# Filling the unused rows of the second layer's DRAM slot table from the normalised-row buffer in two parts, in place of a dedicated zero row and id table

A Trainium2 kernel in raw Bass, reviewed for correctness before it was run.

## The reference

~~~python
import numpy as np
import jax
import jax.numpy as jnp
def _softmax(x, axis=-1):
    return jax.nn.softmax(x, axis=axis)
def _gelu(x):
    return jax.nn.gelu(x, approximate=True)
def _silu(x):
    return jax.nn.silu(x)
def _sigmoid(x):
    return jax.nn.sigmoid(x)
def _layernorm(x, axis=-1, eps=1e-05):
    m = jnp.mean(x, axis=axis, keepdims=True)
    v = jnp.var(x, axis=axis, keepdims=True)
    return (x - m) / jnp.sqrt(v + eps)
def _scatter_add(tgt, idx, src, axis=0):
    return tgt.at[idx].add(src)
def _segment_sum(src, seg, n):
    return jax.ops.segment_sum(src, seg, n)
kernel_name = 'mk_seq_preln_d1_jaxref_r8_396c38'
def setup_inputs(seed: int=0):
    np.random.seed(seed)
    _w = jnp.asarray
    def _L0_attn_setup():
        import jax, jax.numpy as jnp
        import numpy as np
        D = 128
        I = 256
        NH = 4
        DH = I // NH
        QKB = 4
        NQK = I // QKB
        E = 8
        TOPK = 2
        B = 4
        S = 256
        LN_EPS = 1e-05
        CELL_EPS = 1e-06
        def _layernorm(x, w):
            mu = jnp.mean(x, -1, keepdims=True)
            var = jnp.mean(jnp.square(x - mu), -1, keepdims=True)
            return (x - mu) * jax.lax.rsqrt(var + LN_EPS) * w
        def _headwise(x, w):
            h = x.reshape(-1, NQK, QKB)
            return jnp.einsum('tnb,nob->tno', h, w).reshape(-1, I)
        def _expert(x, ln_w, w_up, conv_w, conv_b, q_w, k_w, v_w, ig_w, ig_b, on_w, skip_w, w_down):
            xn = _layernorm(x, ln_w)
            up = xn @ w_up
            x_m, z = (up[:, :I], up[:, I:])
            conv = x_m * conv_w[:, -1] + conv_b
            conv_act = conv * jax.nn.sigmoid(conv)
            q = _headwise(conv_act, q_w)
            k = _headwise(conv_act, k_w)
            v = _headwise(x_m, v_w)
            ig = jnp.concatenate([q, k, v], -1) @ ig_w + ig_b
            qh = q.reshape(-1, NH, DH)
            kh = k.reshape(-1, NH, DH)
            vh = v.reshape(-1, NH, DH)
            qk = jnp.sum(qh * kh, -1) * DH ** (-0.5)
            normalizer = jnp.maximum(jnp.abs(qk), jnp.exp(-ig))
            h = (qk / (normalizer + CELL_EPS))[..., None] * vh
            mu = jnp.mean(h, -1, keepdims=True)
            var = jnp.mean(jnp.square(h - mu), -1, keepdims=True)
            hn = ((h - mu) * jax.lax.rsqrt(var + LN_EPS)).reshape(-1, I) * on_w
            hs = (hn + skip_w * conv_act) * jax.nn.silu(z)
            return x + hs @ w_down
        def _reference_tuple_inner(hidden_states, gate_w, ln_w, w_up, conv_w, conv_b, q_w, k_w, v_w, ig_w, ig_b, fg_w, fg_b, on_w, skip_w, w_down):
            Bz, Sq, Dm = hidden_states.shape
            flat = hidden_states.reshape(-1, Dm)
            router_logits = flat @ gate_w
            rw = jax.nn.softmax(router_logits, -1)
            top_w, top_i = jax.lax.top_k(rw, TOPK)
            top_w = top_w / jnp.sum(top_w, -1, keepdims=True)
            out = jnp.zeros_like(flat)
            for e in range(E):
                we = jnp.sum(jnp.where(top_i == e, top_w, 0.0), -1)
                ye = _expert(flat, ln_w[e], w_up[e], conv_w[e], conv_b[e], q_w[e], k_w[e], v_w[e], ig_w[e], ig_b[e], on_w[e], skip_w[e], w_down[e])
                out = out + we[:, None] * ye
            return (out.reshape(Bz, Sq, Dm), router_logits)
        key = jax.random.key(seed)
        ks = jax.random.split(key, 12)
        rn = lambda k, sh, sc=0.02: jax.random.normal(k, sh, dtype=jnp.float32) * sc
        return {'hidden_states': jax.random.normal(ks[0], (B, S, D), jnp.float32), 'gate_w': rn(ks[1], (D, E)), 'ln_w': jnp.ones((E, D), jnp.float32), 'w_up': rn(ks[2], (E, D, 2 * I)), 'conv_w': rn(ks[3], (E, I, 4), 0.1), 'conv_b': jnp.zeros((E, I), jnp.float32), 'q_w': rn(ks[4], (E, NQK, QKB, QKB), 0.3), 'k_w': rn(ks[5], (E, NQK, QKB, QKB), 0.3), 'v_w': rn(ks[6], (E, NQK, QKB, QKB), 0.3), 'ig_w': rn(ks[7], (E, 3 * I, NH)), 'ig_b': jnp.zeros((E, NH), jnp.float32), 'fg_w': rn(ks[8], (E, 3 * I, NH)), 'fg_b': jnp.zeros((E, NH), jnp.float32), 'on_w': jnp.ones((E, I), jnp.float32), 'skip_w': jnp.ones((E, I), jnp.float32), 'w_down': rn(ks[9], (E, I, D))}
    _L0_attn_in = _L0_attn_setup()
    def _L0_ffn_setup():
        import jax, jax.numpy as jnp
        import numpy as np
        TOP_K = 2
        key = jax.random.key(seed)
        k0, k1, k2, k3, k4 = jax.random.split(key, 5)
        B, S, D, H, E = (4, 256, 128, 256, 8)
        x = jax.random.normal(k0, (B, S, D), dtype=jnp.float32)
        router_w = jax.random.normal(k1, (E, D), dtype=jnp.float32) * D ** (-0.5)
        w_gate = jax.random.normal(k2, (E, D, H), dtype=jnp.float32) * D ** (-0.5)
        w_up = jax.random.normal(k3, (E, D, H), dtype=jnp.float32) * D ** (-0.5)
        w_down = jax.random.normal(k4, (E, H, D), dtype=jnp.float32) * H ** (-0.5)
        return {'x': x, 'router_w': router_w, 'w_gate': w_gate, 'w_up': w_up, 'w_down': w_down}
    _L0_ffn_in = _L0_ffn_setup()
    _d = {'L0_attn_hidden_states': _L0_attn_in['hidden_states'], 'L0_attn_gate_w': _L0_attn_in['gate_w'], 'L0_attn_ln_w': _L0_attn_in['ln_w'], 'L0_attn_w_up': _L0_attn_in['w_up'], 'L0_attn_conv_w': _L0_attn_in['conv_w'], 'L0_attn_conv_b': _L0_attn_in['conv_b'], 'L0_attn_q_w': _L0_attn_in['q_w'], 'L0_attn_k_w': _L0_attn_in['k_w'], 'L0_attn_v_w': _L0_attn_in['v_w'], 'L0_attn_ig_w': _L0_attn_in['ig_w'], 'L0_attn_ig_b': _L0_attn_in['ig_b'], 'L0_attn_fg_w': _L0_attn_in['fg_w'], 'L0_attn_fg_b': _L0_attn_in['fg_b'], 'L0_attn_on_w': _L0_attn_in['on_w'], 'L0_attn_skip_w': _L0_attn_in['skip_w'], 'L0_attn_w_down': _L0_attn_in['w_down'], 'L0_ffn_router_w': _L0_ffn_in['router_w'], 'L0_ffn_w_gate': _L0_ffn_in['w_gate'], 'L0_ffn_w_up': _L0_ffn_in['w_up'], 'L0_ffn_w_down': _L0_ffn_in['w_down']}
    _x0 = _d['L0_attn_hidden_states']
    _d['L0_attn_hidden_states'] = jax.random.normal(jax.random.fold_in(jax.random.key(seed), 1), (8, 256, 128), dtype=_x0.dtype)
    del _x0
    return _d
def reference(L0_attn_hidden_states, L0_attn_gate_w, L0_attn_ln_w, L0_attn_w_up, L0_attn_conv_w, L0_attn_conv_b, L0_attn_q_w, L0_attn_k_w, L0_attn_v_w, L0_attn_ig_w, L0_attn_ig_b, L0_attn_fg_w, L0_attn_fg_b, L0_attn_on_w, L0_attn_skip_w, L0_attn_w_down, L0_ffn_router_w, L0_ffn_w_gate, L0_ffn_w_up, L0_ffn_w_down):
    def _L0_attn_ref(hidden_states, gate_w, ln_w, w_up, conv_w, conv_b, q_w, k_w, v_w, ig_w, ig_b, fg_w, fg_b, on_w, skip_w, w_down):
        import jax, jax.numpy as jnp
        import numpy as np
        D = 128
        I = 256
        NH = 4
        DH = I // NH
        QKB = 4
        NQK = I // QKB
        E = 8
        TOPK = 2
        B = 4
        S = 256
        LN_EPS = 1e-05
        CELL_EPS = 1e-06
        def _layernorm(x, w):
            mu = jnp.mean(x, -1, keepdims=True)
            var = jnp.mean(jnp.square(x - mu), -1, keepdims=True)
            return (x - mu) * jax.lax.rsqrt(var + LN_EPS) * w
        def _headwise(x, w):
            h = x.reshape(-1, NQK, QKB)
            return jnp.einsum('tnb,nob->tno', h, w).reshape(-1, I)
        def _expert(x, ln_w, w_up, conv_w, conv_b, q_w, k_w, v_w, ig_w, ig_b, on_w, skip_w, w_down):
            xn = _layernorm(x, ln_w)
            up = xn @ w_up
            x_m, z = (up[:, :I], up[:, I:])
            conv = x_m * conv_w[:, -1] + conv_b
            conv_act = conv * jax.nn.sigmoid(conv)
            q = _headwise(conv_act, q_w)
            k = _headwise(conv_act, k_w)
            v = _headwise(x_m, v_w)
            ig = jnp.concatenate([q, k, v], -1) @ ig_w + ig_b
            qh = q.reshape(-1, NH, DH)
            kh = k.reshape(-1, NH, DH)
            vh = v.reshape(-1, NH, DH)
            qk = jnp.sum(qh * kh, -1) * DH ** (-0.5)
            normalizer = jnp.maximum(jnp.abs(qk), jnp.exp(-ig))
            h = (qk / (normalizer + CELL_EPS))[..., None] * vh
            mu = jnp.mean(h, -1, keepdims=True)
            var = jnp.mean(jnp.square(h - mu), -1, keepdims=True)
            hn = ((h - mu) * jax.lax.rsqrt(var + LN_EPS)).reshape(-1, I) * on_w
            hs = (hn + skip_w * conv_act) * jax.nn.silu(z)
            return x + hs @ w_down
        def _reference_tuple_inner(hidden_states, gate_w, ln_w, w_up, conv_w, conv_b, q_w, k_w, v_w, ig_w, ig_b, fg_w, fg_b, on_w, skip_w, w_down):
            Bz, Sq, Dm = hidden_states.shape
            flat = hidden_states.reshape(-1, Dm)
            router_logits = flat @ gate_w
            rw = jax.nn.softmax(router_logits, -1)
            top_w, top_i = jax.lax.top_k(rw, TOPK)
            top_w = top_w / jnp.sum(top_w, -1, keepdims=True)
            out = jnp.zeros_like(flat)
            for e in range(E):
                we = jnp.sum(jnp.where(top_i == e, top_w, 0.0), -1)
                ye = _expert(flat, ln_w[e], w_up[e], conv_w[e], conv_b[e], q_w[e], k_w[e], v_w[e], ig_w[e], ig_b[e], on_w[e], skip_w[e], w_down[e])
                out = out + we[:, None] * ye
            return (out.reshape(Bz, Sq, Dm), router_logits)
        return _reference_tuple_inner(hidden_states, gate_w, ln_w, w_up, conv_w, conv_b, q_w, k_w, v_w, ig_w, ig_b, fg_w, fg_b, on_w, skip_w, w_down)[0]
    def _L0_ffn_ref(x, router_w, w_gate, w_up, w_down):
        import jax, jax.numpy as jnp
        import numpy as np
        TOP_K = 2
        B, S, D = x.shape
        E = router_w.shape[0]
        xt = x.reshape(-1, D)
        logits = xt @ router_w.T
        topk_vals, topk_idx = jax.lax.top_k(logits, TOP_K)
        g = jax.nn.sigmoid(topk_vals)
        g = g / (g.sum(axis=-1, keepdims=True) + 1e-10)
        out = jnp.zeros_like(xt)
        for e in range(E):
            ge = jnp.sum(jnp.where(topk_idx == e, g, jnp.zeros_like(g)), axis=-1)
            h = jax.nn.silu(xt @ w_gate[e]) * (xt @ w_up[e])
            out = out + ge[:, None] * (h @ w_down[e])
        return out.reshape(B, S, D)
    x = L0_attn_hidden_states
    x = x + _L0_attn_ref(_layernorm(x, axis=-1), L0_attn_gate_w, L0_attn_ln_w, L0_attn_w_up, L0_attn_conv_w, L0_attn_conv_b, L0_attn_q_w, L0_attn_k_w, L0_attn_v_w, L0_attn_ig_w, L0_attn_ig_b, L0_attn_fg_w, L0_attn_fg_b, L0_attn_on_w, L0_attn_skip_w, L0_attn_w_down)
    x = x + _L0_ffn_ref(_layernorm(x, axis=-1), L0_ffn_router_w, L0_ffn_w_gate, L0_ffn_w_up, L0_ffn_w_down)
    return x
_drawn_inputs = setup_inputs
def setup_inputs(seed=0):
    import zlib
    import numpy as np
    out = dict(_drawn_inputs(seed))
    spreads = {'L0_attn_ln_w': (1.0, 0.6),
     'L0_attn_conv_b': (0.0, 0.8),
     'L0_attn_ig_b': (0.0, 2.0),
     'L0_attn_fg_b': (0.0, 0.1),
     'L0_attn_on_w': (1.0, 0.6),
     'L0_attn_skip_w': (1.0, 0.6)}
    factors = {'L0_attn_gate_w': 8.0,
     'L0_attn_w_up': 8.0,
     'L0_attn_conv_w': 8.0,
     'L0_attn_q_w': 8.0,
     'L0_attn_k_w': 8.0,
     'L0_attn_v_w': 8.0,
     'L0_attn_ig_w': 8.0,
     'L0_attn_w_down': 8.0}
    for name, (base, spread) in spreads.items():
        noise = np.random.default_rng([zlib.crc32(name.encode()), seed]).standard_normal(out[name].shape)
        drawn = base * np.exp(spread * noise) if base else spread * noise
        out[name] = jnp.asarray(drawn.astype(out[name].dtype))
    for name, factor in factors.items():
        out[name] = (out[name] * factor).astype(out[name].dtype)
    return out
~~~

## The kernel before

This version passed the check below.

Parts that the change does not touch are left out, as marked.

~~~python
from contextlib import ExitStack
import concourse.bass as bass
from concourse import mybir
ALU = mybir.AluOpType
ACT = mybir.ActivationFunctionType
F32 = mybir.dt.float32
BF16 = mybir.dt.bfloat16
I32 = mybir.dt.int32
U32 = mybir.dt.uint32
AXX = mybir.AxisListType.X
P = 128
NTOK, D = 2048, 128
TT = NTOK // P
E, TOPK = 8, 2
I = 256
CH = I // P
NH, QB = 4, 4
DH = I // NH
NB = P // QB
TS = 256
HV = TS // P
NA = (TOPK * NTOK + E * (P - 1)) // P
NBIG = TOPK * NTOK // TS
NSM = NA - HV * NBIG
NT = NBIG + NSM
LAST = (NBIG - 1) * TS - (NBIG * TS + NSM * P)
DN = TT // 4
LNT = (NT, (TOPK * (NTOK - DN * P) + E * (P - 1)) // P)
FROM = (0, DN)
WAYS = (1, 4)
RG, RB, RY = 4, 4, 3
PAIRS = TOPK * NTOK
EPS = 1e-5
CELL_EPS = 1e-6
EXP_MAX = 85.0
assert LNT[1] <= NA <= P and P * 2 * TT == PAIRS and NSM == E - 1
WC, WZ, KQ, WV = 0, I, 2 * I, 3 * I
GX, GC = 4 * I, 4 * I + NH
CB, SK, ON = GC + CH * NH, GC + CH * NH + CH, GC + CH * NH + 2 * CH
IB = ON + CH
REC = IB + NH
K, CELL_QK = 7, 5
R2I, R2G, R2H, R2Y = 12, 2, 3, 4
N2 = LNT[1]
GATE, UP, DOWN, REC2 = 0, I, 2 * I, 2 * I + CH * D
def at_least(eng, sem, value):
    if not isinstance(value, int) or value > 0:
        eng.wait_ge(sem, value)
def program(nc, hidden, gate_w, ln_w, w_up, conv_w, conv_b, q_w, k_w, v_w, ig_w, ig_b, on_w,
            skip_w, w_down, router_w, f_gate, f_up, f_down, out):
    with ExitStack() as ctx:
        def sb(name, shape, dt=F32):
            return ctx.enter_context(nc.sbuf_tensor(name, shape, dt))
        def sem(name):
            return ctx.enter_context(nc.semaphore(name))
        psum = ctx.enter_context(nc.psum_tensor("psum", [P, 8, 512], F32))
        bank = [psum[:, i, :] for i in range(8)]
        xrows = nc.dram_tensor("xrows", [NTOK, D], F32, kind="Internal").ap()
        xslots = nc.dram_tensor("xslots", [N2 * P, D + 1], F32, kind="Internal").ap()
        yrows = [nc.dram_tensor(f"yrows{l}", [PAIRS + NA * P, D], F32, kind="Internal").ap() for l in range(2)]
        ident = sb("ident", [P, P])
        lower = sb("lower", [P, P], BF16)
        ones = sb("ones", [P, P], BF16)
        iota_p = sb("iota_p", [P, P], BF16)
        iota_a = sb("iota_a", [P, NA])
        part = sb("part", [P, 1])
        pairno = sb("pairno", [P, TT * TOPK])
        spare = sb("spare", [P, NA])
        ekey = sb("ekey", [P, E])
        tilecut = sb("tilecut", [P, NTOK // P])
        upto = sb("upto", [P, E, E])
        tileno = sb("tileno", [P, LNT[1] + 1])
        blockmask = sb("blockmask", [P, NB])
        headmask = sb("headmask", [P, 2])
        centre = sb("centre", [P, P])
        headsum = sb("headsum", [P, CH, NH])
        neghalf = sb("neghalf", [P, TT])
        x = sb("x", [P, TT, D])
        x1 = sb("x1", [P, TT, D + 1])
        pid = sb("pid", [P, TOPK, TT], I32)
        fid = sb("fid", [P, N2], U32)
        zrow = sb("zrow", [P, D])
        xn = sb("xn", [P, TT, D])
        xres = x
        x1T = sb("x1T", [P, TT, P])
        bn = sb("bn", [P, TT, 6])
        mv = sb("mv", [P, TT, 2])
        veps = sb("veps", [P, 2, TT])
        rstd = sb("rstd", [P, 2, TT])
        nmean = sb("nmean", [P, TT])
        shift = sb("shift", [P, 2, TT])
        lg = sb("lg", [P, TT, E])
        key = sb("key", [P, TT, E])
        top = sb("top", [P, TT, TOPK])
        kmax = sb("kmax", [P, TT])
        pick = sb("pick", [P, TT, TOPK, E])
        picked = sb("picked", [P, TT + 1, E], BF16)
        cmpn = sb("cmpn", [P, E, NTOK // P])
        cmp8 = sb("cmp8", [P, 2, E, E])
        units = sb("units", [P, 2, E])
# ... lines 101 to 111 left out
        slot = sb("slot", [P, TT * TOPK])
        sloti = sb("sloti", [P, TT * TOPK], I32)
        loi = sb("loi", [P, TT * TOPK], I32)
        hii = sb("hii", [P, TT * TOPK], I32)
        lof = sb("lof", [P, TT * TOPK])
        hif = sb("hif", [P, TT * TOPK])
        slotu = sb("slotu", [P, TT * TOPK], U32)
        cmpj = sb("cmpj", [1, LNT[1] + 1, E])
        ej = sb("ej", [1, LNT[1] + 1])
        expert = [sb(f"expert{l}", [1, LNT[l] + 1], I32) for l in range(2)]
        onehot = sb("onehot", [P, TT * TOPK, P], BF16)
        rhs32 = sb("rhs32", [P, TT * TOPK * 3 * NA // 2])
# ... lines 124 to 126 left out
        unused = sb("unused", [P, NA])
        pairi = sb("pairi", [P, NA], U32)
        gidx = [sb("gidx", [P, NA], U32)]
        sidx = [sb("sidx", [P, NA], U32)]
        ex = sb("ex", [P, TT, TOPK])
        den = sb("den", [P, TT, TOPK])
# ... lines 133 to 154 left out
        wbuf = blocks[:].rearrange("p m n -> p (m n)")
        rbuf = wbuf[:, 0:RB * REC].rearrange("p (b n) -> p b n", b=RB)
        wdbuf = wbuf[:, RB * REC:RB * (REC + CH * D)].rearrange("p (b c d) -> p b c d", b=RB, c=CH)
        xg = sb("xg", [P, RG, HV, D])
        yx = sb("yx", [P, RY, 2, TS])
# ... lines 160 to 199 left out
        s_rstd = [sem(f"rstd_ready{l}") for l in range(2)]
        s_x1 = [sem(f"normed_ready{l}") for l in range(2)]
        s_xn = sem("xn_ready")
        s_used, s_paired = sem("used_ready"), sem("paired_ready")
# ... lines 204 to 225 left out
        s_scat = [[sem(f"scattered{l}{b}") for b in range(n)] for l, n in ((0, RY),)]
        s_wbuf = [[sem(f"weights_in{l}{b}") for b in range(n)] for l, n in ((0, RB),)]
        s_wdbuf = [sem(f"wdown_in{b}") for b in range(RB)]
        s_gi = [sem(f"gi_copied{l}") for l in range(1)]
        s_xtp = [sem(f"xT_psum{l}") for l in range(2)]
# ... lines 231 to 242 left out
        s_g, s_thg, s_gg, s_hh, s_htp, s_hts = (sem(n) for n in (
            "gate_up_psum", "tanh_gate", "gated", "ffn_h", "hT_psum", "hT_copied"))
        s_fid, s_fill, s_slot, s_id1 = (sem(n) for n in ("fill_ids_ready", "slots_filled", "slots_ready", "pair_ids_ready"))
        s_disp, s_rows2 = sem("rows_dispatched"), sem("second_rows_copied")
        s_dg, s_dth, s_dgg, s_dhh, s_dy, s_dacc = (sem(n) for n in (
# ... lines 248 to 257 left out
        PC, Z, A, YX = bank[0], bank[1], bank[6], bank[7]
        VP = [psum[:, 2 + 2 * b:4 + 2 * b, :] for b in range(2)]
        VC = [t[:, :, 0:I] for t in VP]
        VT = VC
        IG = [t[:, :, I:I + NH] for t in VP]
        QK = [t[:, :, I + 8:I + 8 + NH] for t in VP]
        Y, XT = YX[:, 0:TS], YX[:, TS:2 * TS]
# ... lines 265 to 278 left out
        def dense_set(n):
            return 1 if n >= CH * (E - 1) else n % 2
        def tile1(j):
            return 0 <= j < NT
        def halves(j):
            return HV if j < NBIG else 1
        def unit(j):
            return HV * j if j < NBIG else j + NBIG
        def first(buf, j):
            return buf[:, :, 0:halves(j) * P]
        def landed(j):
            return sum(16 * halves(i) for i in range(j % RG, j + 1, RG))
        def scattered(j):
            return sum(16 * halves(i) for i in range(j % RY, j + 1, RY)) if j >= 0 else 0
        def active(l, u, b, back=0):
            return not isinstance(u, int) or 0 <= WAYS[l] * u + b - back < LNT[l]
# ... lines 295 to 300 left out
        def _(sp):
            for c in range(4):
                sp.dma_start(x[:, quarter(c), :], x_v[:, quarter(c), :]).then_inc(s_x[c], 16)
            sp.dma_start(gate[:], gate_w).then_inc(s_gate, 16)
            r = E * CH
            for m, w in enumerate((conv_b, on_w, skip_w)):
                sp.dma_start(raw3[m * r:(m + 1) * r, :], w.rearrange("e (c p) -> (e c) p", c=CH)).then_inc(s_raw, 16)
            sp.dma_start(raw3[3 * r:3 * r + E, :], ln_w).then_inc(s_raw, 16)
            sp.dma_start(raw3[3 * r + E:3 * r + 2 * E, :], router_w).then_inc(s_raw, 16)
            sp.dma_start(rec[:, :, IB:IB + NH], ig_b.unsqueeze(0).to_broadcast([P, E, NH])).then_inc(s_ib, 16)
            sp.dma_start(wraw[:], w_up.rearrange("e d n -> d e n")).then_inc(s_wraw, 16)
            sp.wait_ge(s_raw, 16 * 10)
            sp.dma_start(wd1[:], w_down.rearrange("e (c p) d -> p e c d", p=P)).then_inc(s_late, 16)
            sp.dma_start(rec2[:, :, GATE:GATE + I], f_gate.rearrange("e d n -> d e n")).then_inc(s_late, 16)
            sp.dma_start(rec2[:, :, UP:UP + I], f_up.rearrange("e d n -> d e n")).then_inc(s_late, 16)
            for c in range(CH):
                sp.dma_start(rec2[:, :, DOWN + c * D:DOWN + (c + 1) * D],
                             f_down.rearrange("e (c p) d -> p e c d", p=P)[:, :, c, :]).then_inc(s_late, 16)
            sp.wait_ge(s_fid, 2)
            xsv = xslots.rearrange("(j p) d -> p j d", p=P)
            sp.dma_start(xsv[:, :, 0:D], zrow[:].unsqueeze(1).to_broadcast([P, N2, D])).then_inc(s_fill, 16)
            sp.dma_start(xsv[:, :, D:D + 1].bitcast(U32), fid[:].unsqueeze(2), allow_slow_non_contiguous=True).then_inc(s_fill, 16)
            sp.wait_ge(s_xn, 2)
            sp.dma_start(xrows.rearrange("(p i) d -> p i d", i=TT), xn[:]).then_inc(s_rows[0], 16)
            sp.wait_ge(s_exp[0], 1)
            sp.wait_ge(s_rec, E)
            sp.wait_ge(s_par2, 3)
            sp.wait_ge(s_kq, 2 * E)
            sp.wait_ge(s_wc, E)
            sp.wait_ge(s_wz, E)
            sp.wait_ge(s_late, 80)
            def load_expert(l, u, b, body):
                if active(l, u, b):
                    body(sp.value_load(expert[l][0:1, bass.ds(WAYS[l] * u + b, 1)], min_val=0, max_val=E - 1))
            def load1(j):
                if tile1(j):
                    b = j % RB
                    at_least(sp, s_ig, j - RB + 1)
                    at_least(sp, s_cask, j - RB + 1)
                    at_least(sp, s_h1, j - RB + 1)
                    e = sp.value_load(expert[0][0:1, j:j + 1], min_val=0, max_val=E - 1)
                    sp.dma_start(rbuf[:, b, :], rec[:, bass.ds(e, 1), :].rearrange("p a n -> p (a n)"))\
                        .then_inc(s_wbuf[0][b], 16)
            def load_down(j):
                if tile1(j):
                    b = j % RB
                    at_least(sp, s_y[0], j - RB + 1)
                    e = sp.value_load(expert[0][0:1, j:j + 1], min_val=0, max_val=E - 1)
                    sp.dma_start(wdbuf[:, b], wd1[:, bass.ds(e, 1), :, :].rearrange("p a c d -> p (a c) d"))\
                        .then_inc(s_wdbuf[b], 16)
            for j in range(NT + 1):
                load1(j)
                load_down(j - 1)
            def load_pairs(l):
                for b in range((RY, R2Y)[l]):
                    if l == 0:
                        sp.wait_ge(s_scat[0][b], max(scattered(j) for j in range(b, NT, RY)))
                    else:
                        sp.wait_ge(s_scat2[b], 16 * ((N2 - b + R2Y - 1) // R2Y))
                yv = yrows[l][0:PAIRS, :].rearrange("(p m) d -> p m d", p=P)
                for c in range(l, 4):
                    m = PAIRS // P // 4
                    sp.dma_start(ypair[:, c * m:(c + 1) * m, :], yv[:, c * m:(c + 1) * m, :])\
                        .then_inc(s_yin[l][c], 16)
            load_pairs(0)
            sp.wait_ge(s_disp, 16 * TOPK * (TT - DN))
            sp.wait_ge(s_late, 80)
            for j in range(N2):
                if j >= R2I:
                    sp.wait_ge(s_xtp[1], j - R2I + 1)
                    sp.wait_ge(s_scat2[(j - R2I) % R2Y], 16 * ((j - R2I) // R2Y + 1))
                sp.dma_start(xin2[:, j % R2I, :], xslots[j * P:(j + 1) * P, :]).then_inc(s_in2[j % R2I], 16)
            load_pairs(1)
            for c in range(4):
                m = TT // 4
                if c == 0:
                    sp.wait_ge(s_dacc, E)
                else:
                    sp.wait_ge(s_out, c)
                sp.dma_start(out_v[:, c * m:(c + 1) * m, :], xres[:, c * m:(c + 1) * m, :])\
                    .then_inc(s_st_out, 16)
            sp.wait_ge(s_st_out, 64)
        def paired(eng):
            n = TT * TOPK
            eng.tensor_tensor(rhs[:, :, NA:2 * NA], rhs[:, :, 2 * NA:], pairno[:].unsqueeze(2).to_broadcast([P, n, NA]), ALU.mult)\
                .then_inc(s_paired, 1)
        def spread_blocks(m):
            n = E * CH
            nc.vector.tensor_tensor(
                blocks[:, m * n:(m + 1) * n, 0:P].rearrange("p m (n b) -> p m n b", b=QB),
                blockmask[:][:, None, :, None].to_broadcast([P, n, NB, QB]),
                qkvT[:, :, m * n:(m + 1) * n].rearrange("p b m -> p m b").unsqueeze(2).to_broadcast([P, n, NB, QB]),
                ALU.mult).then_inc(s_blk[m], 1)
            if m == 0:
                nc.vector.tensor_copy(blocks[:, 0:n, P:].rearrange("p (e c) h -> p e c h", c=CH),
                                igT[:].rearrange("p h (e s) -> p e s h", e=E)[:, :, CH:2 * CH, :]).then_inc(s_blk[m], 1)
        @block.gpsimd
        def _(pool):
            g = nc.gpsimd
            count = [0]
            def done(ins):
                count[0] += 1
                ins.then_inc(s_pool, 1)
                pool.wait_ge(s_pool, count[0])
            def select(t, pattern, base, cm, op=ALU.is_ge):
                done(g.affine_select(out=t, in_=t, compare_op=op, fill=0.0, base=base,
                                     pattern=pattern, channel_multiplier=cm))
            done(g.memset(ident[:], 0.0))
            done(g.affine_select(out=ident[:], in_=ident[:], compare_op=ALU.not_equal, fill=1.0, base=0,
                                 pattern=[[-1, P]], channel_multiplier=1))
            g.memset(picked[:], 0.0)
            g.memset(neghalf[:], -0.5)
            g.memset(zrow[:], 0.0).then_inc(s_fid, 1)
            done(g.memset(blockmask[:], 1.0))
            select(blockmask[:], [[-QB, NB]], 0, 1)
            select(blockmask[:], [[QB, NB]], QB - 1, -1)
            def norms(k, cols, sem_out):
                done(g.tensor_tensor(rstd[:, k, cols], veps[:, k, cols], neghalf[:, cols], ALU.pow))
                g.tensor_tensor(shift[:, k, cols], nmean[:, cols], rstd[:, k, cols], ALU.mult).then_inc(sem_out, 1)
            for c in range(4):
                pool.wait_ge(s_veps[0], c + 1)
                norms(0, quarter(c), s_rstd[0])
            done(g.memset(headmask[:], 1.0))
            select(headmask[:], [[-DH, 2]], 0, 1)
            select(headmask[:], [[DH, 2]], DH - 1, -1)
            done(g.memset(headsum[:], 0.0))
            for c in range(CH):
                g.tensor_scalar(headsum[:, c, 2 * c:2 * c + 2], headmask[:], DH ** -0.5 / 4, None, ALU.mult)
            done(g.tensor_scalar(centre[:].rearrange("p (k r) -> p k r", k=2),
                                 headmask[:].unsqueeze(2).to_broadcast([P, 2, DH]), -1.0 / DH, None, ALU.mult))
            done(g.tensor_tensor(centre[:], centre[:], ident[:], ALU.add))
            for p in range(2):
                g.tensor_copy(cig[:, p, 0, 0:P], centre[:])
                g.tensor_copy(cig[:, p, 1, NH:], centre[:])
            small = dict(allow_small_or_imprecise_dtypes=True)
            done(g.iota(ekey[:], pattern=[[-1, E]], base=E, channel_multiplier=0, **small))
            done(g.memset(lower[:], 1.0))
            select(lower[:], [[1, P]], -1, -1)
            g.memset(ones[:], 1.0)
            done(g.memset(upto[:], 1.0))
            select(upto[:], [[1, E], [-1, E]], 0, 0)
            g.iota(tilecut[:], pattern=[[P, NTOK // P]], base=0, channel_multiplier=0, **small)
            g.iota(tileno[:], pattern=[[1, LNT[1] + 1]], base=0, channel_multiplier=0, **small)
            g.iota(iota_p[:], pattern=[[1, P]], base=0, channel_multiplier=0, **small)
            g.iota(iota_a[:], pattern=[[1, NA]], base=0, channel_multiplier=0, **small)
            g.iota(part[:], pattern=[[0, 1]], base=0, channel_multiplier=1, **small)
            g.iota(pairno[:], pattern=[[1, TT * TOPK]], base=0, channel_multiplier=0, **small)
            done(g.iota(spare[:], pattern=[[P, NA]], base=PAIRS, channel_multiplier=1, **small))
            g.iota(fid[:], pattern=[[P, N2]], base=PAIRS, channel_multiplier=1).then_inc(s_fid, 1)
            for k in range(TOPK):
                g.iota(pid[:, k, :], pattern=[[TOPK, TT]], base=k, channel_multiplier=TOPK * TT).then_inc(s_id1, 1)
            g.memset(cmpj[:], 0.0).then_inc(s_const, 1)
            pool.wait_ge(s_parT, 1)
            pool.wait_ge(s_wraw, 16)
            at = 3 * E * CH
            def fold(e):
                w = parT[:, at + e:at + e + 1]
                g.tensor_scalar(wraw[:, e, 0:I], wraw[:, e, 0:I], w, None, ALU.mult).then_inc(s_wl, 1)
                if e >= 2:
                    pool.wait_ge(s_pV, e - 1)
                g.tensor_copy(cig[:, e % 2].rearrange("p c n -> p (c n)")[:, P:P + CH * NH].rearrange("p (c h) -> p c h", c=CH),
                              igT[:, :, 6 * e + 2 * CH:6 * e + 3 * CH].rearrange("p h c -> p c h")).then_inc(s_cig, 1)
            for e in range(2):
                fold(e)
            pool.wait_ge(s_vepsn, 1)
            norms(1, slice(0, TT), s_rstdn)
            pool.wait_ge(s_rstdn, 1)
            def renormed(i):
                return g.tensor_scalar(xn[:, i, :], x[:, i, :], rstd[:, 1, i:i + 1], shift[:, 1, i:i + 1], ALU.mult, ALU.add)
# ... lines 470 to 475 left out
            def gather1(j):
                if not tile1(j):
                    return
                b = j % RG
                at_least(pool, s_xtp[0], j - RG + 1)
                for h in range(halves(j)):
                    g.indirect_dma_start(
                        xg[:, b, h, :], None, xrows,
                        bass.IndirectOffsetOnAxis(ap=gidx[0][:, unit(j) + h:unit(j) + h + 1], axis=0)).then_inc(s_gath[0][b], 16)
            def scatter1(j):
                if not tile1(j):
                    return
                b = j % RY
                pool.wait_ge(s_yx, j + 5)
                for h in range(halves(j)):
                    g.indirect_dma_start(
                        yrows[0], bass.IndirectOffsetOnAxis(ap=sidx[0][:, unit(j) + h:unit(j) + h + 1], axis=0),
                        yx[:, (j + 2) % RY, 0, h * D:(h + 1) * D], None).then_inc(s_scat[0][b], 16)
            pool.wait_ge(s_rows[0], 16)
            pool.wait_ge(s_gi[0], 1)
            for j in range(RG):
                gather1(j)
            pool.wait_ge(s_idx[0], 1)
            for s in range(NT + 2):
                if tile1(s):
                    pool.wait_ge(s_c2ve, s + 1)
                    at_least(pool, s_ss, s)
                    n = halves(s)
                    g.tensor_tensor(rh[:, 0:n], c2ve[:, 0:n], neghalf[:, 0:n * NH].rearrange("p (h k) -> p h k", h=n),
                                    ALU.pow).then_inc(s_rh, 1)
                scatter1(s - 2)
                gather1(s + RG)
            def second_rows(c):
                pool.wait_ge(s_x1[1], c + 1)
                g.tensor_copy(rows2[:, (c - 1) * DN:c * DN, 0:D], x1[:, quarter(c), 0:D]).then_inc(s_rows2, 1)
            for c in range(4):
                pool.wait_ge(s_veps[1], c + 1)
                norms(0, quarter(c), s_rstd[1])
                if c == 1:
                    pool.wait_ge(s_perm[0], 1)
                if c >= 2:
                    second_rows(c - 1)
            second_rows(3)
            pool.wait_ge(s_rows2, 3)
            pool.wait_ge(s_fill, 32)
            pool.wait_ge(s_id1, TOPK + 2)
            pool.wait_ge(s_slot, 1)
            for k in range(TOPK):
                for i in range(DN, TT):
                    c = TOPK * i + k
                    g.indirect_dma_start(
                        xslots, bass.IndirectOffsetOnAxis(ap=slotu[:, c:c + 1], axis=0),
                        (rows2[:, i - DN, :] if k else x1[:, i, :]), None).then_inc(s_disp, 16)
            for j in range(N2):
                pool.wait_ge(s_yb, j + 1)
                pool.wait_ge(s_in2[j % R2I], 16 * (j // R2I + 1))
                g.indirect_dma_start(
                    yrows[1], bass.IndirectOffsetOnAxis(ap=xin2[:, j % R2I, D:D + 1].bitcast(U32), axis=0),
                    yb2[:, j % R2Y, :], None).then_inc(s_scat2[j % R2Y], 16)
        @block.scalar
        def _(act):
# ... lines 537 to 542 left out
            def normed(l, src, c):
# ... lines 544 to 546 left out
                for i in range(c * TT // 4, (c + 1) * TT // 4):
                    ins = a.activation(x1[:, i, 0:D], src[:, i, :], ACT.Identity, bias=shift[:, 0, i:i + 1], scale=rstd[:, 0, i:i + 1])
                ins.then_inc(s_x1[l], 1)
            def transposed(l, q):
                act.wait_ge(s_x1T[l], q + 1)
# ... lines 552 to 606 left out
            def loop1(s):
                def active1(k):
                    return tile1(s + k)
                if active1(0):
                    b, r = s % 2, s % RB
                    act.wait_ge(s_z, s + 1)
                    at_least(act, s_zz, s - 1)
# ... lines 614 to 627 left out
                if active1(1):
                    j = s + 1
                    b, r = j % 2, j % RB
                    act.wait_ge(s_pc, j + 1)
                    act.wait_ge(s_wbuf[0][r], 16 * (j // RB + 1))
                    at_least(act, s_ca, CH * (j - 1))
                    for c in range(CH):
                        a.activation(pre[:, b, c, 0:halves(j) * P], PC[:, c * TS:c * TS + halves(j) * P], ACT.Identity,
                                     bias=rbuf[:, r, CB + c:CB + c + 1]).then_inc(s_pre, 1)
                    act.wait_ge(s_pre, CH * j + CH)
                    a.activation(first(thc[:, b], j), first(pre[:, b], j), ACT.Tanh, scale=0.5).then_inc(s_thc, 1)
                if active1(-2):
                    at_least(act, s_scat[0][(s - 2) % RY], scattered(s - 2 - RY))
                if active1(2):
                    act.wait_ge(s_xtp[0], s + 3)
                    at_least(act, s_z, s)
                    at_least(act, s_v, s)
                if active1(-2) and active1(2):
                    a.activation(yx[:, s % RY].rearrange("p k t -> p (k t)"), YX, ACT.Copy).then_inc(s_yx, 1)
                elif active1(2):
                    a.activation(yx[:, s % RY, 1, :], XT, ACT.Copy).then_inc(s_yx, 1)
                else:
                    act.wait_ge(s_y[0], s - 1)
                    a.activation(yx[:, s % RY, 0, :], Y, ACT.Copy).then_inc(s_yx, 1)
            for s in range(-2, NT + 2):
                loop1(s)
            act.wait_ge(s_id1, TOPK)
            act.wait_ge(s_perm[0], 1)
            for k, ids in enumerate((x1[:, DN:, D:D + 1], rows2[:, :, D:D + 1])):
                a.activation(ids.bitcast(I32), pid[:, k, DN:].unsqueeze(2), ACT.Copy).then_inc(s_id1, 1)
            for c in range(4):
                normed(1, xres, c)
                transposed(1, c)
            act.wait_ge(s_top[1], 1)
            a.activation(ex[:], den[:], ACT.Exp, scale=-1.0).then_inc(s_ex[1], 1)
            def dense_tanh(n):
                p = dense_set(n)
                act.wait_ge(s_dg, n + 1)
                at_least(act, s_dgg, n - 1)
                a.activation(thd[:, n % 2], GUd[p][0], ACT.Tanh, scale=0.5).then_inc(s_dth, 1)
            for n in range(CH * (E - 1)):
                dense_tanh(n)
            def loop2(s):
                if 0 <= s + 2 < N2:
                    j = s + 2
                    act.wait_ge(s_xtp[1], j + 1)
                    at_least(act, s_g, j - R2Y + 1)
                    a.activation(xT2[:, j % R2Y, :], XT2, ACT.Copy).then_inc(s_xts, 1)
                if 0 <= s - 2 < N2:
                    j = s - 2
                    act.wait_ge(s_htp, j + 1)
                    at_least(act, s_y[1], j - R2H + 1)
                    a.activation(hT2[:, j % R2H, :], HT2, ACT.Copy).then_inc(s_hts, 1)
                if 0 <= s < N2:
                    act.wait_ge(s_g, s + 1)
                    at_least(act, s_gg, s - R2G + 1)
                    a.activation(th2[:, s % R2G, :], GU2[s % R2G][:, 0:I], ACT.Tanh, scale=0.5).then_inc(s_thg, 1)
                if 0 <= s - 3 < N2:
                    j = s - 3
                    act.wait_ge(s_y[1], j + 1)
                    if j >= R2Y:
                        act.wait_ge(s_scat2[j % R2Y], 16 * (j // R2Y))
                    a.activation(yb2[:, j % R2Y, :], Y2, ACT.Copy).then_inc(s_yb, 1)
            for s in range(-2, N2 + 3):
                loop2(s)
                if s in (-2, 0):
                    dense_tanh(CH * E - 2 if s < 0 else CH * E - 1)
        @block.tensor
        def _(pe):
# ... lines 697 to 699 left out
            def route_transposes(l, q):
                pe.wait_ge(s_x1[l], q + 1)
                if q >= 2:
                    pe.wait_ge(s_x1Tc[l], q - 1)
                for i in range(4):
                    ins = t.transpose(bank[5 + q % 2][:, i * P:(i + 1) * P], x1[:, 4 * q + i, 0:D], ident[:])
                ins.then_inc(s_x1T[l], 1)
            def route_logits(l, q, w):
                pe.wait_ge(s_x1Tc[l], q + 1)
                for i in range(4 * q, 4 * q + 4):
                    ins = t.matmul(Lp[:, i * E:(i + 1) * E], x1T[:, i, :], w, start=True, stop=True)
                ins.then_inc(s_lg[l], 1)
            def param_transposes():
# ... lines 713 to 718 left out
            def route_rank(l):
                pe.wait_ge(s_picked[l], 1)
                pe.wait_ge(s_const, 1)
                pk = picked[:].rearrange("p i e -> p (i e)")
                t.matmul(Rp[:, FROM[l] * E:], lower[:], pk[:, FROM[l] * E:], start=True, stop=False, skip_group_check=True)
                for i in range(FROM[l], TT):
                    n = TT - i
                    ins = t.matmul(Rp[:, (i + 1) * E:].rearrange("p (n e) -> p n e", e=E), ones[:],
                                   picked[:, i:i + 1, :].to_broadcast([P, n, E]), start=False, stop=(i == TT - 1),
                                   skip_group_check=True)
                ins.then_inc(s_rank[l], 1)
            def route_perm(l):
# ... lines 731 to 737 left out
            def prepare1(e):
# ... lines 739 to 744 left out
                if e == 0:
                    pe.wait_ge(s_blk[0], 2)
                    pe.wait_ge(s_blk[1], 1)
                    pe.wait_ge(s_blk[2], 1)
                else:
                    pe.wait_ge(s_vT, e)
                pe.wait_ge(s_cig, e + 1)
                for c in range(CH):
                    o = c * (P + NH)
                    ins = t.matmul(bank[1][:, o:o + P + NH], blocks[:, 2 * r + e * CH + c, 0:P], cig[:, e % 2, c, :], start=True, stop=True)
                ins.then_inc(s_pV, 1)
                if e:
                    pe.wait_ge(s_kq, 2 * e)
                for c in range(CH):
                    o = c * (P + NH)
                    q, k = blocks[:, e * CH + c], blocks[:, r + e * CH + c]
                    t.matmul(bank[2][:, o:o + P + NH], k[:, 0:P], q, start=True, stop=False, skip_group_check=True)
                    ins = t.matmul(bank[2][:, o + P:o + P + NH], q[:, 0:P], igT[:, :, 6 * e + c], start=False, stop=True,
                                   skip_group_check=True)
                ins.then_inc(s_pKQ, 1)
            def prepare2(e):
# ... lines 766 to 775 left out
                for c in range(CH):
                    ins = t.matmul(bank[4][:, c * P:(c + 1) * P + NH], mT[:, p, c, :], vT[:, p, c, :], start=(c == 0),
                                   stop=(c == CH - 1), skip_group_check=True)
                ins.then_inc(s_pWv, 1)
            route_transposes(0, 0)
# ... lines 781 to 813 left out
            def project(dst, j, col, src, c):
                n = halves(j) * P
                return t.matmul(dst[:, c * TS:c * TS + n], rbuf[:, j % RB, col + c * P:col + (c + 1) * P], src[:, 0:n],
                                start=True, stop=True)
            def xin(j):
                return yx[:, (j - 2) % RY, 1, :]
            def loop1(s):
                b, r = s % 2, s % RB
                if tile1(s):
                    at_least(pe, s_prod, s)
# ... lines 824 to 830 left out
                    for h in range(halves(s)):
                        ins = t.matmul(VP[b][:, h, 0:I + NH], xin(s)[:, h * P:(h + 1) * P],
                                       rbuf[:, r, WV:WV + I + NH], start=True, stop=False, skip_group_check=True)
                    ins.then_inc(s_v, 1)
                    for h in range(halves(s)):
# ... lines 836 to 840 left out
                if tile1(s + 1):
                    j = s + 1
                    pe.wait_ge(s_yx, j + 1)
                    pe.wait_ge(s_wbuf[0][j % RB], 16 * (j // RB + 1))
                    at_least(pe, s_pre, CH * j)
                    for c in range(CH):
# ... lines 847 to 861 left out
                if tile1(s - 2):
                    j = s - 2
                    pe.wait_ge(s_wdbuf[j % RB], 16 * (j // RB + 1))
                    pe.wait_ge(s_hs, j + 1)
                    at_least(pe, s_yx, s + 2)
# ... lines 867 to 914 left out
            def loop2(s):
# ... lines 916 to 920 left out
                if 0 <= s < N2:
# ... lines 922 to 925 left out
                    t.matmul(GU2[s % R2G], xT2[:, s % R2Y, :],
                             rec2[:, bass.ds(expert_of[s], 1), GATE:GATE + 2 * I].rearrange("p a n -> p (a n)"),
                             start=True, stop=True).then_inc(s_g, 1)
                if 0 <= s < N2 - 1:
                    expert_of[s + 1] = pe.value_load(expert[1][0:1, s + 1:s + 2], min_val=0, max_val=E - 1)
# ... lines 931 to 955 left out
        def _(dve):
# ... lines 957 to 1101 left out
            def loop1(s):
# ... lines 1103 to 1120 left out
                if back:
                    dve.wait_ge(s_ss, s)
                    at_least(dve, s_vt, s - 1)
                    v.tensor_tensor(vs[:, 0:kn].rearrange("p h (k d) -> p h k d", d=DH),
                                    VC[kb][:, 0:kn].rearrange("p h (k d) -> p h k d", d=DH),
                                    ss[:, 0:kn].unsqueeze(3).to_broadcast([P, kn, NH, DH]), ALU.mult).then_inc(s_vs, 1)
                if up:
                    dve.wait_ge(s_ig, s + 1)
# ... lines 1129 to 1138 left out
                    v.scalar_tensor_tensor(negqk[:, 0:n], QK[nb][:, 0:n], -1.0, eig[:, 0:n], ALU.mult, ALU.max).then_inc(s_cell, 1)
                    dve.wait_ge(s_cell, base + 1)
                    v.tensor_tensor(nrm[:, 0:n], negqk[:, 0:n], QK[nb][:, 0:n], ALU.max).then_inc(s_cell, 1)
                    dve.wait_ge(s_cell, base + 2)
                    v.tensor_scalar(nrm6[:, 0:n], nrm[:, 0:n], CELL_EPS, None, ALU.add).then_inc(s_cell, 1)
                    dve.wait_ge(s_cell, base + 3)
                    v.reciprocal(rn[:, 0:n], nrm6[:, 0:n]).then_inc(s_cell, 1)
                    dve.wait_ge(s_cell, base + 4)
                    v.tensor_tensor(cc[:, 0:n], QK[nb][:, 0:n], rn[:, 0:n], ALU.mult).then_inc(s_cell, 1)
                    dve.wait_ge(s_cell, base + CELL_QK)
                    v.tensor_tensor(c2[:, 0:n], cc[:, 0:n], cc[:, 0:n], ALU.mult).then_inc(s_cell, 1)
                if ahead:
# ... lines 1151 to 1154 left out
                if up:
                    dve.wait_ge(s_cell, base + 6)
                    dve.wait_ge(s_var, s + 1)
                    v.tensor_tensor(c2v[:, 0:n], var[:, 0:n * NH].rearrange("p (h k) -> p h k", h=n), c2[:, 0:n], ALU.mult).then_inc(s_cell, 1)
                if ahead:
                    ca_chunk(nb, 1, halves(s + 1) * P)
                if up:
                    dve.wait_ge(s_cell, base + 7)
                    v.tensor_scalar(c2ve[:, 0:n], c2v[:, 0:n], EPS, None, ALU.add).then_inc(s_c2ve, 1)
                if back:
# ... lines 1165 to 1230 left out
_INS = ["hidden_states", "gate_w", "ln_w", "w_up", "conv_w", "conv_b", "q_w", "k_w", "v_w", "ig_w", "ig_b",
        "on_w", "skip_w", "w_down"]
_FFN = ["router_w", "w_gate", "w_up", "w_down"]
def kernel(**inputs):
# ... lines 1235 to 1240 left out
    for name in ["L0_attn_" + n for n in _INS] + ["L0_ffn_" + n for n in _FFN]:
        a = _np.ascontiguousarray(inputs[name])
        arrays[f"in_{name}"] = a
        args.append(nc.dram_tensor(f"in_{name}", a.shape, _mybir.dt.from_np(a.dtype), kind="ExternalInput").ap())
    args.append(nc.dram_tensor("out_0", inputs["L0_attn_hidden_states"].shape, _mybir.dt.float32, kind="ExternalOutput").ap())
# ... lines 1246 to 1248 left out
~~~

## The change

The slot table `xslots` must hold finite rows and harmless destination ids wherever no token is dispatched. This version drops the `zrow` and `fid` buffers. It writes the spare ids into the otherwise idle last column of `x1` and copies whole 129-wide rows of `x1` into `xslots`, so each run is contiguous. Since `x1` holds only 16 of the 31 tiles, the fill runs as two DMAs, placed inside the first layer's expert loop where the queue has room.

~~~diff
--- before.py
+++ after.py
@@ -41,8 +41,9 @@
 REC = IB + NH
 K, CELL_QK = 7, 5
 R2I, R2G, R2H, R2Y = 12, 2, 3, 4
 N2 = LNT[1]
+FILL = ((0, TT), (TT, N2))
 GATE, UP, DOWN, REC2 = 0, I, 2 * I, 2 * I + CH * D
 def at_least(eng, sem, value):
     if not isinstance(value, int) or value > 0:
         eng.wait_ge(sem, value)
@@ -77,10 +78,8 @@
         neghalf = sb("neghalf", [P, TT])
         x = sb("x", [P, TT, D])
         x1 = sb("x1", [P, TT, D + 1])
         pid = sb("pid", [P, TOPK, TT], I32)
-        fid = sb("fid", [P, N2], U32)
-        zrow = sb("zrow", [P, D])
         xn = sb("xn", [P, TT, D])
         xres = x
         x1T = sb("x1T", [P, TT, P])
         bn = sb("bn", [P, TT, 6])
@@ -315,12 +314,8 @@
             sp.dma_start(rec2[:, :, UP:UP + I], f_up.rearrange("e d n -> d e n")).then_inc(s_late, 16)
             for c in range(CH):
                 sp.dma_start(rec2[:, :, DOWN + c * D:DOWN + (c + 1) * D],
                              f_down.rearrange("e (c p) d -> p e c d", p=P)[:, :, c, :]).then_inc(s_late, 16)
-            sp.wait_ge(s_fid, 2)
-            xsv = xslots.rearrange("(j p) d -> p j d", p=P)
-            sp.dma_start(xsv[:, :, 0:D], zrow[:].unsqueeze(1).to_broadcast([P, N2, D])).then_inc(s_fill, 16)
-            sp.dma_start(xsv[:, :, D:D + 1].bitcast(U32), fid[:].unsqueeze(2), allow_slow_non_contiguous=True).then_inc(s_fill, 16)
             sp.wait_ge(s_xn, 2)
             sp.dma_start(xrows.rearrange("(p i) d -> p i d", i=TT), xn[:]).then_inc(s_rows[0], 16)
             sp.wait_ge(s_exp[0], 1)
             sp.wait_ge(s_rec, E)
@@ -347,11 +342,19 @@
                     at_least(sp, s_y[0], j - RB + 1)
                     e = sp.value_load(expert[0][0:1, j:j + 1], min_val=0, max_val=E - 1)
                     sp.dma_start(wdbuf[:, b], wd1[:, bass.ds(e, 1), :, :].rearrange("p a c d -> p (a c) d"))\
                         .then_inc(s_wdbuf[b], 16)
+            xsv = xslots.rearrange("(j p) d -> p j d", p=P)
+            def fill(k):
+                j0, j1 = FILL[k]
+                sp.wait_ge(s_x1[0], 4)
+                sp.wait_ge(s_fid, k + 1)
+                sp.dma_start(xsv[:, j0:j1, :], x1[:, 0:j1 - j0, :]).then_inc(s_fill, 16)
             for j in range(NT + 1):
                 load1(j)
                 load_down(j - 1)
+                if j in (RB, 3 * RB):
+                    fill(0 if j == RB else 1)
             def load_pairs(l):
                 for b in range((RY, R2Y)[l]):
                     if l == 0:
                         sp.wait_ge(s_scat[0][b], max(scattered(j) for j in range(b, NT, RY)))
@@ -409,12 +412,15 @@
             done(g.affine_select(out=ident[:], in_=ident[:], compare_op=ALU.not_equal, fill=1.0, base=0,
                                  pattern=[[-1, P]], channel_multiplier=1))
             g.memset(picked[:], 0.0)
             g.memset(neghalf[:], -0.5)
-            g.memset(zrow[:], 0.0).then_inc(s_fid, 1)
             done(g.memset(blockmask[:], 1.0))
             select(blockmask[:], [[-QB, NB]], 0, 1)
             select(blockmask[:], [[QB, NB]], QB - 1, -1)
+            def spare_ids(k):
+                j0, j1 = FILL[k]
+                g.iota(x1[:, 0:j1 - j0, D:D + 1].bitcast(I32), pattern=[[P, j1 - j0], [0, 1]], base=PAIRS + P * j0,
+                       channel_multiplier=1).then_inc(s_fid, 1)
             def norms(k, cols, sem_out):
                 done(g.tensor_tensor(rstd[:, k, cols], veps[:, k, cols], neghalf[:, cols], ALU.pow))
                 g.tensor_tensor(shift[:, k, cols], nmean[:, cols], rstd[:, k, cols], ALU.mult).then_inc(sem_out, 1)
             for c in range(4):
@@ -445,9 +451,9 @@
             g.iota(iota_a[:], pattern=[[1, NA]], base=0, channel_multiplier=0, **small)
             g.iota(part[:], pattern=[[0, 1]], base=0, channel_multiplier=1, **small)
             g.iota(pairno[:], pattern=[[1, TT * TOPK]], base=0, channel_multiplier=0, **small)
             done(g.iota(spare[:], pattern=[[P, NA]], base=PAIRS, channel_multiplier=1, **small))
-            g.iota(fid[:], pattern=[[P, N2]], base=PAIRS, channel_multiplier=1).then_inc(s_fid, 1)
+            spare_ids(0)
             for k in range(TOPK):
                 g.iota(pid[:, k, :], pattern=[[TOPK, TT]], base=k, channel_multiplier=TOPK * TT).then_inc(s_id1, 1)
             g.memset(cmpj[:], 0.0).then_inc(s_const, 1)
             pool.wait_ge(s_parT, 1)
@@ -504,8 +510,11 @@
                     g.tensor_tensor(rh[:, 0:n], c2ve[:, 0:n], neghalf[:, 0:n * NH].rearrange("p (h k) -> p h k", h=n),
                                     ALU.pow).then_inc(s_rh, 1)
                 scatter1(s - 2)
                 gather1(s + RG)
+                if s == 2 * RB:
+                    pool.wait_ge(s_fill, 16)
+                    spare_ids(1)
             def second_rows(c):
                 pool.wait_ge(s_x1[1], c + 1)
                 g.tensor_copy(rows2[:, (c - 1) * DN:c * DN, 0:D], x1[:, quarter(c), 0:D]).then_inc(s_rows2, 1)
             for c in range(4):
@@ -651,8 +660,9 @@
                     a.activation(yx[:, s % RY, 0, :], Y, ACT.Copy).then_inc(s_yx, 1)
             for s in range(-2, NT + 2):
                 loop1(s)
             act.wait_ge(s_id1, TOPK)
+            act.wait_ge(s_fill, 32)
             act.wait_ge(s_perm[0], 1)
             for k, ids in enumerate((x1[:, DN:, D:D + 1], rows2[:, :, D:D + 1])):
                 a.activation(ids.bitcast(I32), pid[:, k, DN:].unsqueeze(2), ACT.Copy).then_inc(s_id1, 1)
             for c in range(4):
~~~

## The check

The check is the build for the chip, then a run in the instruction-level simulator with its race detector on. The run must end, and the outputs must be finite and agree with the reference within bounds. The ways it can end:

A. it passes
B. a data race: two accesses to the same memory (SBUF, PSUM or DRAM) that nothing orders, a PSUM bank conflict among them
C. a semaphore race: a wait that different increments can meet, or an increment or clear that is not ordered with a wait and can change what the wait sees
D. deadlock or hang: instructions wait on each other for ever, whether the build finds the cycle, the simulator stops, or the run times out
E. NaN or inf turns up in an output or on the way
F. wrong values: finite, but they differ from the reference by more than the check allows
G. a read of memory that was never written or still holds another tile's data, or an access out of bounds
H. the build refuses the kernel: no space, an operand or instruction that the hardware rules do not allow, or a check of the builder such as low-precision accumulation
I. the chip stops the program with an error

## The review, before the run

Sizes: TT=16, NA=39, NBIG=16, NSM=7, NT=23, DN=4 and N2=31. So `FILL = ((0,16),(16,31))`.

**Deadlock, the largest risk, because two queues now wait on each other mid-loop.**
- SP issues `fill(0)` at j=4, after `load1(4)`, which needs only tile 0 (`s_ig`, `s_cask`, `s_h1` ≥ 1). `load_down(3)` has no positive wait. `s_x1[0]` ≥ 4 and `s_fid` ≥ 1 come from setup.
- Pool waits `s_fill` ≥ 16 at s=8. By then `s_c2ve` ≥ 9 has passed, and nothing in `fill(0)` needs Pool beyond s=8.
- SP issues `fill(1)` at j=12 and waits `s_fid` ≥ 2, so Pool must finish s=8.
- Pool at s=8 needs c2ve of tile 8, `s_yx` ≥ 11 for `scatter1(6)` and `s_xtp` ≥ 9 for `gather1(12)`.
- `s_yx`=11 is ACT `loop1(8)`. It uses weights up to tile 9, the down-projection of tile 6 and the transpose of tile 10.
- SP has already issued `load1` through 12 and `load_down` through 11. Gather 10 was issued at Pool s=6. There is no cycle.
- ACT's new `s_fill` ≥ 32 comes after its whole first loop and only needs SP past j=12.

**Ordering on `x1`, column D.**
- `spare_ids(0)` is read by `fill(0)` behind `s_fid` ≥ 1.
- `spare_ids(1)` overwrites after `pool.wait_ge(s_fill, 16)`, so the first DMA has finished reading.
- `fill(1)` waits `s_fid` ≥ 2.
- ACT writes the real ids into `x1[:, DN:, D:D+1]` only after `s_fill` ≥ 32. This orders both the write after the DMA read and the write after Pool's write.

**Ordering on `x1`, columns 0:D.**
- `normed(0, …)` finishes before `s_x1[0]` = 4, which `fill` waits for.
- `normed(1, …)` follows ACT's `s_fill` wait in program order.
- PE transposes only read these columns.
- Pool's early id write may overlap ACT's writes and PE's reads in time, but the bytes are disjoint. The passing version already had unordered interleaved accesses, such as the separate `rec2` GATE and UP DMAs and the two former fills of `xslots`.

**Ordering on `xslots`.** The two fills cover disjoint tiles. Dispatch waits `s_fill` ≥ 32, and SP's reload waits for all of `s_disp`.

**Semaphore counts.**
- `s_fid` receives two increments, one per `spare_ids` call, in Pool order.
- `s_fill` receives 16 and then 16. The second DMA cannot start until Pool has seen the first 16, so no partial increments can mix.
- `s_id1` is unchanged at 2+2.

**Uninitialised reads.** All 16 tiles of columns 0:D and all of column D are written before `fill(0)`. `fill(1)` uses tiles 0 to 14, a subset.

**Indices.** The id for slot j*128+p is `PAIRS + P*j0 + 128*(j-j0) + p`, the same value as the old `fid`. The maximum is 4096+3967, inside `PAIRS + NA*P` = 9088. Ids are unique, so spare scatters hit distinct rows, none below `PAIRS`.

**Shapes and dtypes.** The iota pattern `[[P, n],[0, 1]]` matches the output `[P, n, 1]`. The same 4-byte `bitcast(I32)` of this column is already used by ACT. The DMA is F32 to F32, so id bits are copied, and small integers are not NaN patterns. The 516-byte inner run is contiguous on both sides.

**Numerics.** Spare slots now carry finite normalised rows instead of zeros. Each passes through its expert independently and lands in a spare row that `load_pairs` never reads (`yrows[l][0:PAIRS]`). With finite values the identity transpose leaves neighbours unaffected.

**Space.** Two buffers disappear. No visible line still names them.

Least trust goes to the lifetime of `x1` through the first layer. An omitted DVE line that wrote it before `s_fill` reached 32, with nothing ordering it against `fill(1)`, would race with `fill(1)`. The visible layer-0 residual uses `xres = x`, so `x1` looks read-only there.

Chances: A 89%, B 4%, C 1%, D 2%, E 0.5%, F 1%, G 1%, H 1%, I 0.5%.

Forecast: A

## The result

The version passed the check. It also gave the right result on a Trainium2 chip.

## Which parts matter

Each of these was run through the same check:

- the change without its part at lines 81 to 322 (from `fid = sb("fid", [P, N2], U32)`) of the kernel before: deadlocked ("DeadlockException: Deadlock detected! / simulate(): machine quiescent with 17 timeline(s) still parked — deadlock: /   core 0 I-1105: parked on SemWait { wait: SyncWait { sync_type: semaphore, id: 142, ant_name: Some("xrows_stored0"), wait_mode: sem_ge_imm, wait_value: Some(16), wait_reg: None }, receive_overhead_ns: 8 }")
- the change without its part at lines 351 to 354 (from `for j in range(NT + 1):`) of the kernel before: deadlocked ("DeadlockException: Deadlock detected! / simulate(): machine quiescent with 31 timeline(s) still parked — deadlock: /   core 0 I-1261: parked on SemWait { wait: SyncWait { sync_type: semaphore, id: 218, ant_name: Some("slots_filled"), wait_mode: sem_ge_imm, wait_value: Some(16), wait_reg: None }, receive_overhead_ns: 35 }")

## Why

**Two queues that wait on each other.** This is the riskiest place.
- SP issues `fill(0)` at j=4, after `load1(4)` and `load_down(3)`. It waits `sp.wait_ge(s_x1[0], 4)` and `s_fid` ≥ 1, and both come from setup.
- Pool, at the end of trip s=8, waits `pool.wait_ge(s_fill, 16)` and then runs `spare_ids(1)`.
- SP issues `fill(1)` at j=12 and waits for `s_fid` ≥ 2.

To finish s=8, Pool needs `s_yx` ≥ 11 in `scatter1(6)`. ACT's `loop1` starts at -2 and increments `s_yx` once a trip, so the eleventh increment is in `loop1(8)`. Before it, that trip waits for the weights of tile 9. At j=12 SP has already issued `load1(9)` and `load_down(6)`, so no cycle closes.

A slip to `j in (RB, 2 * RB)` would close one. SP would stop at j=8 with `load1(9)` behind the fill, PE would wait for tile 9's weights, DVE for PE, and Pool for DVE (not run).

**Moving the old fill off the setup path.** One run kept the part at lines 81 to 322 as it was, so `sp.wait_ge(s_fid, 2)` still stood before the store of `xrows`.
- In Pool's order, `spare_ids(0)` comes first, then `pool.wait_ge(s_rows[0], 16)`, then the loop that holds `spare_ids(1)`.
- In SP's order, the wait for `s_fid` = 2 comes before the store that raises `s_rows[0]`.

With the `zrow` memset gone, only one increment of `s_fid` precedes Pool's wait. Pool waits for SP's store and SP waits for Pool's second id write. The run reports a wait on "xrows_stored0" for 16, which fits; the line that names this semaphore is left out.

**The fill itself.** The run without the new SP part has no `fill` call, and nothing else visible raises `s_fill`. Pool reaches its wait at s=8 and stays there: "slots_filled", value 16.

**Column D of `x1`.** It holds three sets of values in turn.
- `spare_ids(0)` is ordered before the first DMA by `s_fid` ≥ 1.
- `spare_ids(1)` is ordered after that DMA's read by `s_fill` ≥ 16.
- The real pair ids are ordered after the second DMA's read by `act.wait_ge(s_fill, 32)`.

That ACT wait also holds back `normed(1, …)`, which rewrites columns 0:D. Without it no visible wait on `s_fill` itself stands between the second DMA's read and ACT's id write. A real id copied into a spare slot would send that slot's output to a live pair row (not run).

**One semaphore for two DMAs.** The Trainium skill's page on DMA bandwidth and descriptors says that only the full 16 means landed, and that two DMAs in flight on one semaphore can meet a wait early. Here the second cannot start until Pool has seen the first 16, because it waits for `s_fid` = 2.

**Values.** Old and new ids agree: `base=PAIRS + P * j0` with step P gives `PAIRS` + 128j + p. All lie at or above `PAIRS`, and `load_pairs` reads only `yrows[l][0:PAIRS]`. Finite normalised rows in place of zeros therefore do not reach the output.

**Not settled.** The two runs with a part left out show that the parts depend on each other. Neither tests the WAR waits on `x1` or the margin in the choice of j=12. The DVE lines that might touch `x1` are left out; the race detector reported nothing in the full version.

## On a chip

A simulator pass leaves open how far apart the fills, the expert loads and the id writes fall in real time; the order rests on waits for engine increments such as `s_fid` and for full DMA counts, and the skill's DMA page says that a full count means that the data has landed. This version also gave the right result on a Trainium2 chip. Nothing shown gives its speed there, or its behaviour over many runs.

## The review in hindsight

The forecast was right. The deciding step was the deadlock trace with numbers: "`s_yx`=11 is ACT `loop1(8)`. It uses weights up to tile 9" set against "SP has already issued `load1` through 12 and `load_down` through 11". It shows that everything Pool's trip 8 depends on is ahead of the second fill in SP's queue. The two runs with a part left out both deadlocked, so the danger that the review called the largest risk was real, although its chances put a data race (4%) above a deadlock (2%).

The semaphore step, that the second DMA cannot start until Pool has seen the first 16, also closed the doubt about partial counts.

It stated that "`s_x1[0]` ≥ 4 and `s_fid` ≥ 1 come from setup" but did not say why the old fill had to leave the setup path, which the first of those runs shows. That is an omission, not an error.

The place it trusted least, the use of `x1` by omitted DVE lines, was named openly as unseen, and the race detector found nothing there.

## What to carry to other kernels

When a semaphore's last increment moves from setup into a loop, look for every earlier wait on its full count: here an old wait for 2 left before a store that the loop needs deadlocked the kernel. When a DMA is placed inside another queue's loop, count which trip of each engine its wait needs, and check that this queue has already issued what those trips use. Where two DMAs share a semaphore and some wait is for the first alone, make sure the second cannot start before the first has reached its full 16.
